# A change to a kernel

A Trainium2 kernel in raw Bass. Each change is traced through the code before it is run; then its result is given, and at the end why.

## The inputs

The reference program's inputs, by name, type and shape:

~~~text
r_dense: float32 [2048, 128]
ids: int32 [2048, 26]
tbl_0: float32 [1000, 128]
tbl_1: float32 [125000, 128]
tbl_2: float32 [1250, 128]
tbl_3: float32 [12500, 128]
tbl_4: float32 [1250, 128]
tbl_5: float32 [12500, 128]
tbl_6: float32 [1000, 128]
tbl_7: float32 [1000, 128]
tbl_8: float32 [1000, 128]
tbl_9: float32 [1000, 128]
tbl_10: float32 [12500, 128]
tbl_11: float32 [1250, 128]
tbl_12: float32 [1250, 128]
tbl_13: float32 [1000, 128]
tbl_14: float32 [12500, 128]
tbl_15: float32 [1000, 128]
tbl_16: float32 [12500, 128]
tbl_17: float32 [12500, 128]
tbl_18: float32 [1000, 128]
tbl_19: float32 [1250, 128]
tbl_20: float32 [1000, 128]
tbl_21: float32 [1000, 128]
tbl_22: float32 [1000, 128]
tbl_23: float32 [1250, 128]
tbl_24: float32 [1000, 128]
tbl_25: float32 [12500, 128]
W_top1: float32 [479, 512]
b_top1: float32 [512]
W_top2: float32 [512, 256]
b_top2: float32 [256]
W_top3: float32 [256, 1]
~~~

## The kernel

This version passes the check below.

~~~python
from contextlib import ExitStack
import concourse.bass as bass
from concourse import mybir
F32 = mybir.dt.float32
F32R = mybir.dt.float32r
BF16 = mybir.dt.bfloat16
I32 = mybir.dt.int32
U32 = mybir.dt.uint32
ALU = mybir.AluOpType
ACT = mybir.ActivationFunctionType
P = 128
LOG_P = 7
GROUP = 4
TILES = 2
FPB = 4
UNIT = 8
RING = 3
BUFS = 4
STAGE = 8 * P
TABLED = [6, 7, 8, 9, 20, 21, 22]
def feature_order(nemb):
    return [0] + [1 + f for f in range(nemb) if f not in TABLED] + [1 + f for f in TABLED]
def dlrm_tower(nc, dense, ids, tables, w1, w2, b2, w3, out):
    B = dense.shape[0]
    NEMB = len(tables)
    NF = NEMB + 1
    order = feature_order(NEMB)
    NT = len(TABLED)
    NG = NF - NT
    H1, H2 = w1.shape[2], w2.shape[1]
    PASSES = B // (P * TILES)
    NS = P * TILES
    TG = -(-NG // FPB)
    UNITS = P // (GROUP * UNIT)
    SHIFTS = (NF - 1) // 2
    ZC = 3
    ZR = NF * SHIFTS // ZC
    C1, O1, O2 = ZC + 1, H1 // P, H2 // P
    QS = NS // GROUP
    GT = P // GROUP
    TC = STAGE // P
    ROWS = [tables[f].shape[0] for f in TABLED]
    ids_t = ids.rearrange("(t p) f -> t p f", p=P)
    dense_t = dense.rearrange("(t p) d -> t p d", p=P)
    out_row = out.rearrange("b a -> a b")
    LAST = [("l1", 0), ("l1", 1), ("l2",), ("l3",)]
    LAG = 2
    TURN0, TURN1 = ([("turn", k, g) for g in range(TG)] for k in range(TILES))
    LOOKS = [("look", t) for t in range(NT)]
    FILLS = {
        "first": LOOKS + TURN0 + TURN1,
        "second": TURN0 + LOOKS + TURN1,
        "steady": TURN0 + LOOKS[:BUFS] + LAST[0:1] + LOOKS[BUFS:] + TURN1 + LAST[1:],
        "last": TURN0 + LOOKS + TURN1 + LAST,
    }
    assert len(FILLS["steady"]) % RING == 0
    def kind_of(i):
        return {0: "first", 1: "second", PASSES - 1: "last"}.get(i, "steady") if isinstance(i, int) else "steady"
    def fill_number(i, what):
        if isinstance(i, int) and i < LAG:
            return len(FILLS["first"]) * i + FILLS[kind_of(i)].index(what)
        before = len(FILLS["first"]) * LAG
        if isinstance(i, int) and i >= PASSES:
            return before + len(FILLS["steady"]) * (PASSES - LAG) + len(LAST) * (i - PASSES) + LAST.index(what)
        return (i - LAG) * len(FILLS["steady"]) + before + FILLS[kind_of(i)].index(what)
    def bank(i, what):
        if isinstance(i, int):
            return fill_number(i, what) % RING
        return (len(FILLS["first"]) * LAG + FILLS["steady"].index(what)) % RING
    with ExitStack() as ctx:
        def sb(name, shape, dt=F32):
            return ctx.enter_context(nc.sbuf_tensor(name, shape, dt))
        def psum(name, shape):
            return ctx.enter_context(nc.psum_tensor(name, shape, F32))
        def sem(name):
            return ctx.enter_context(nc.semaphore(name))
        idx = sb("idx", [P, TILES, NEMB], I32)
        emb = sb("emb", [P, TILES, NG, P])
        xt = sb("xt", [P, TILES, P, NF])
        ident = sb("ident", [P, P])
        row_of_int = sb("row_of_int", [P, TC], I32)
        row_of = sb("row_of", [P, TC])
        pick = sb("pick", [2 * NT, NT], BF16)
        ids_turned = sb("ids_turned", [2 * NT, B], BF16)
        table = sb("table", [P, NT, 2, TC, P], F32R)
        onehot = sb("onehot", [P, BUFS, TC, NS], F32R)
        zb = sb("zb", [P, GROUP * NF, QS])
        zs = sb("zs", [P, C1, NS])
        zs_hi = sb("zs_hi", [P, C1, NS], F32R)
        zs_lo = sb("zs_lo", [P, C1, NS], F32R)
        w1_hi = sb("w1_hi", [P, C1, H1], F32R)
        w1_lo = sb("w1_lo", [P, C1, H1], F32R)
        w2_hi = sb("w2_hi", [P, O1, H2], F32R)
        w2_lo = sb("w2_lo", [P, O1, H2], F32R)
        w3s = sb("w3s", [P, O2])
        b2s = sb("b2s", [P, O2])
        h1_hi = sb("h1_hi", [P, O1, NS], F32R)
        h1_lo = sb("h1_lo", [P, O1, NS], F32R)
        h2 = sb("h2", [P, O2, NS])
        yrow = h2[0:1, 0, :]
        ring = [psum(f"ring{r}", [P, 512]) for r in range(RING)]
        idb = psum("idb", [P, 2, NS])
        zps = [psum(f"zps{e}", [P, UNIT, P]) for e in range(2)]
        bounce = nc.dram_tensor("bounce", (GROUP, NF + 1, NF + SHIFTS, QS), F32, kind="Internal").ap()
        flat_zb = zb[:, :, :].rearrange("p m s -> p (m s)")
        IN_ZB = GROUP * NF * QS // STAGE
        stage = [zs[:, :, :].rearrange("p c s -> p (c s)")]
        stage += [flat_zb[:, x * STAGE:(x + 1) * STAGE] for x in range(IN_ZB)]
        NB_T = B // P
        ids_all = flat_zb[:, IN_ZB * STAGE:IN_ZB * STAGE + NB_T * NEMB].bitcast(I32).rearrange(
            "p (t f) -> p t f", f=NEMB)
        halves_int = h2[:, 0, 0:NB_T * 2 * NT].bitcast(I32).rearrange("p (t h) -> p t h", h=2 * NT)
        halves = h2[:, 1, 0:NB_T * 2 * NT].rearrange("p (t h) -> p t h", h=2 * NT)
        WPC = STAGE // H1
        PIECES = [("table", t) for t in range(NT)] + [("w2", 0)] + [("w1", c) for c in range(0, C1, WPC)]
        STAGE_OF = [n % len(stage) for n in range(len(PIECES))]
        def piece_before(n):
            return max([x for x in range(n) if STAGE_OF[x] == STAGE_OF[n]], default=None)
        consts_zero = sem("consts_zero")
        consts_made = sem("consts_made")
        stage_zero = sem("stage_zero")
        stage_loaded = [sem(f"stage_loaded{h}") for h in range(len(stage))]
        piece_hi = sem("piece_hi")
        piece_lo = sem("piece_lo")
        small_loaded = sem("small_loaded")
        ids_loaded = sem("ids_loaded")
        halves_step = sem("halves_step")
        ids_turned_full = sem("ids_turned_full")
        ids_turned_taken = sem("ids_turned_taken")
        bias_step = sem("bias_step")
        idx_ready = [sem(f"idx_ready{k}") for k in range(TILES)]
        dense_ready = [sem(f"dense_ready{k}") for k in range(TILES)]
        tile_opened = sem("tile_opened")
        gathered = [[sem(f"gathered{k}_{g}") for g in range(TG)] for k in range(TILES)]
        ring_full = sem("ring_full")
        ring_taken = sem("ring_taken")
        idb_opened = sem("idb_opened")
        idb_full = sem("idb_full")
        onehot_made = sem("onehot_made")
        z_full = [sem(f"z_full{e}") for e in range(2)]
        z_taken = [sem(f"z_taken{e}") for e in range(2)]
        sp_passed = sem("sp_passed")
        bounce_written = sem("bounce_written")
        bounce_read = sem("bounce_read")
        pool_written = sem("pool_written")
        pool_read = sem("pool_read")
        dense_placed = sem("dense_placed")
        zs_hi_made = sem("zs_hi_made")
        zs_lo_made = sem("zs_lo_made")
        h1_hi_made = sem("h1_hi_made")
        h1_lo_made = sem("h1_lo_made")
        h1_opened = sem("h1_opened")
        yrow_free = sem("yrow_free")
        def i_is(i, n):
            return isinstance(i, int) and i == n
        READ = []
        for shift in range(1, SHIFTS + 1):
            at = (shift - 1) * NF
            cuts = sorted({0, NF} | {c * ZR - at for c in range(ZC) if 0 < c * ZR - at < NF})
            READ += [(shift, a, b, (at + a) % ZR, (at + a) // ZR) for a, b in zip(cuts, cuts[1:])]
        READS = len(READ)
        WRITE = [(j, 0, NF) for j in range(GROUP)] + [(j, NF, NF + SHIFTS) for j in range(GROUP)]
        WRITES = len(WRITE)
        POOL_WRITES, POOL_READS = 2, 4
        def written_before(i):
            return 16 * (WRITES * i - (POOL_WRITES if i_is(i, PASSES) else 0))
        def read_before(i):
            return 16 * (READS * i - (POOL_READS if i_is(i, PASSES) else 0))
        def write_bounce(eng, writes, done):
            for j, m0, m1 in writes:
                eng.dma_start(bounce[j, 0:NF, m0:m1, :], zb[j * NF:(j + 1) * NF, j * NF:j * NF + m1 - m0, :]
                              ).then_inc(done, 16)
        def read_bounce(eng, reads, done):
            flat = bounce.rearrange("j n m s -> j (n m s)")
            step = (NF + SHIFTS + 1) * QS
            for shift, n0, n1, row, chunk in reads:
                diagonal = flat[:, shift * QS:shift * QS + NF * step].rearrange("j (n x) -> n j x", x=step)
                eng.dma_start(zs[row:row + n1 - n0, chunk, :].rearrange("n (j s) -> n j s", s=QS),
                              diagonal[n0:n1, :, 0:QS]).then_inc(done, 16)
        def turned(g):
            return range(g * FPB, min(NG, (g + 1) * FPB))
        PAIR_FILLS = -(-NT // 2)
        ZU = TILES * UNITS // 2
        def last_before(t):
            return max(x for x in range(NT) if x % BUFS == t % BUFS)
        block = ctx.enter_context(nc.Block())
        @block.sync
        def _(sp):
            def load_tile(i, k):
                t = TILES * i + k
                sp.dma_start(idx[:, k, :], ids_t[bass.ds(t, 1), :, :].rearrange("a p f -> p (a f)")
                             ).then_inc(idx_ready[k], 16)
                sp.dma_start(emb[:, k, 0, :], dense_t[bass.ds(t, 1), :, :].rearrange("a p d -> p (a d)")
                             ).then_inc(dense_ready[k], 16)
            for k in range(TILES):
                load_tile(0, k)
            sp.dma_start(ids_all, ids.rearrange("(t p) f -> p t f", p=P)).then_inc(ids_loaded, 16)
            sp.wait_ge(stage_zero, len(stage))
            for n, (kind, x) in enumerate(PIECES):
                if piece_before(n) is not None:
                    sp.wait_ge(piece_lo, piece_before(n) + 1)
                loaded, to = stage_loaded[STAGE_OF[n]], stage[STAGE_OF[n]]
                if kind == "table":
                    full = ROWS[x] // P
                    view = to.rearrange("p (c d) -> p c d", d=P)
                    sp.dma_start(view[:, 0:full, :], tables[TABLED[x]][0:full * P, :].rearrange("(c p) d -> p c d", p=P)
                                 ).then_inc(loaded, 16)
                    if ROWS[x] > full * P:
                        sp.dma_start(view[0:ROWS[x] - full * P, full, :], tables[TABLED[x]][full * P:ROWS[x], :]
                                     ).then_inc(loaded, 16)
                elif kind == "w2":
                    sp.dma_start(to.rearrange("p (c o) -> p c o", o=H2), w2.rearrange("(c p) o -> p c o", p=P)
                                 ).then_inc(loaded, 16)
                else:
                    sp.dma_start(to.rearrange("p (c o) -> p c o", o=H1), w1[:, x:x + WPC, :]
                                 ).then_inc(loaded, 16)
            sp.dma_start(w3s[:], w3).then_inc(small_loaded, 16)
            sp.dma_start(b2s[:], b2).then_inc(small_loaded, 16)
            def bounce_out(i, writes):
                for e in range(2):
                    sp.wait_ge(z_taken[e], ZU * i + ZU)
                    sp.sem_inc(sp_passed, 1)
                if not (isinstance(i, int) and i == 0):
                    sp.wait_ge(bounce_read, 16 * READS * i)
                    sp.sem_inc(sp_passed, 1)
                write_bounce(sp, writes, bounce_written)
            def bounce_in(i, reads):
                sp.wait_ge(bounce_written, written_before(i + 1))
                sp.sem_inc(sp_passed, 1)
                if i_is(i, PASSES - 1):
                    sp.wait_ge(pool_written, 16 * POOL_WRITES)
                if isinstance(i, int) and i == 0:
                    sp.wait_ge(bias_step, 1)
                else:
                    sp.wait_ge(zs_lo_made, i)
                read_bounce(sp, reads, bounce_read)
            def next_tile(i, k):
                sp.wait_ge(ring_full, fill_number(i, ("turn", k, TG - 1)) + 1)
                sp.sem_inc(sp_passed, 1)
                load_tile(i + 1, k)
            def one_pass(i):
                bounce_out(i - 1, WRITE)
                next_tile(i, 0)
                bounce_in(i - 1, READ)
                next_tile(i, 1)
            next_tile(0, 0)
            next_tile(0, 1)
            one_pass(1)
            with sp.Fori(LAG, PASSES - 1) as i:
                one_pass(i)
            bounce_out(PASSES - 2, WRITE)
            bounce_in(PASSES - 2, READ)
            bounce_out(PASSES - 1, WRITE[:-POOL_WRITES])
            bounce_in(PASSES - 1, READ[:-POOL_READS])
            sp.wait_ge(bounce_read, read_before(PASSES))
            sp.wait_ge(pool_read, 16 * POOL_READS)
        def piece_dmas(kind, x):
            return 2 if kind == "table" and ROWS[x] % P else 1
        def piece_loaded(n):
            return 16 * sum(piece_dmas(*PIECES[x]) for x in range(n + 1) if STAGE_OF[x] == STAGE_OF[n])
        def piece_split(kind, x):
            if kind == "table":
                return [table[:, x, h, :, :].rearrange("p c d -> p (c d)") for h in range(2)]
            if kind == "w2":
                return [w[:, :, :].rearrange("p c o -> p (c o)") for w in (w2_hi, w2_lo)]
            return [w[:, x:x + WPC, :].rearrange("p c o -> p (c o)") for w in (w1_hi, w1_lo)]
        @block.gpsimd
        def _(pool):
            def gather_tile(i, k):
                pool.wait_ge(idx_ready[k], 16 * i + 16)
                pool.sem_inc(tile_opened, 1)
                for g in range(TG):
                    for x in turned(g):
                        if x == 0:
                            continue
                        f = order[x] - 1
                        pool.indirect_dma_start(
                            emb[:, k, x, :], None, tables[f],
                            bass.IndirectOffsetOnAxis(ap=idx[:, k, f:f + 1].bitcast(U32), axis=0),
                        ).then_inc(gathered[k][g], 16)
            nc.gpsimd.memset(ident[:], 0.0).then_inc(consts_zero, 1)
            nc.gpsimd.memset(pick[:], 0.0).then_inc(consts_zero, 1)
            nc.gpsimd.iota(row_of_int[:], pattern=[[P, TC]], base=0, channel_multiplier=1).then_inc(consts_made, 1)
            pool.wait_ge(consts_zero, 2)
            nc.gpsimd.affine_select(out=ident[:], in_=ident[:], compare_op=ALU.not_equal, fill=1.0, base=0,
                                    pattern=[[-1, P]], channel_multiplier=1).then_inc(consts_made, 1)
            nc.gpsimd.affine_select(out=pick[:], in_=pick[:], compare_op=ALU.not_equal, fill=float(P), base=0,
                                    pattern=[[-1, NT]], channel_multiplier=1).then_inc(consts_zero, 1)
            pool.wait_ge(consts_zero, 3)
            nc.gpsimd.affine_select(out=pick[:], in_=pick[:], compare_op=ALU.not_equal, fill=1.0, base=-NT,
                                    pattern=[[-1, NT]], channel_multiplier=1).then_inc(consts_made, 1)
            for k in range(TILES):
                gather_tile(0, k)
            with pool.Fori(1, PASSES) as i:
                for k in range(TILES):
                    gather_tile(i, k)
            for e in range(2):
                pool.wait_ge(z_taken[e], ZU * PASSES)
            pool.wait_ge(bounce_read, 16 * READS * (PASSES - 1))
            write_bounce(pool, WRITE[-POOL_WRITES:], pool_written)
            pool.wait_ge(bounce_written, written_before(PASSES))
            pool.wait_ge(pool_written, 16 * POOL_WRITES)
            pool.wait_ge(zs_lo_made, PASSES - 1)
            read_bounce(pool, READ[-POOL_READS:], pool_read)
        def take_z(eng, copy, e, i, k, u):
            if k == 0 and u == e and not (isinstance(i, int) and i == 0):
                eng.wait_ge(bounce_written, 16 * WRITES * i)
            eng.wait_ge(z_full[e], ZU * i + (k * UNITS + u) // 2 + 1)
            s0 = k * GT + u * UNIT
            last = copy(zb[0:GROUP * NF, :, s0:s0 + UNIT],
                        zps[e][0:GROUP * NF, :, 0:GROUP * NF].rearrange("p g m -> p m g"))
            last.then_inc(z_taken[e], 1)
        @block.vector
        def _(dve):
            def make_onehot(i, t):
                dve.wait_ge(idb_full, PAIR_FILLS * i + t // 2 + 1)
                if t >= BUFS:
                    dve.wait_ge(ring_full, fill_number(i, ("look", t - BUFS)) + 1)
                elif not (isinstance(i, int) and i == 0):
                    dve.wait_ge(ring_full, fill_number(i - 1, ("look", last_before(t))) + 1)
                nc.vector.tensor_tensor(
                    onehot[:, t % BUFS, :, :],
                    idb[:, t % 2, :].unsqueeze(1).to_broadcast([P, TC, NS]),
                    row_of[:].unsqueeze(2).to_broadcast([P, TC, NS]),
                    ALU.is_equal).then_inc(onehot_made, 1)
            def split_h1(i, x):
                n = 2 * (i - LAG) + x + 1
                dve.wait_ge(h1_hi_made, n)
                nc.vector.scalar_tensor_tensor(
                    out=h1_lo[:, 2 * x:2 * x + 2, :].rearrange("p o s -> p (o s)"), in0=ring[bank(i, ("l1", x))][:],
                    scalar=0.0, in1=h1_hi[:, 2 * x:2 * x + 2, :].rearrange("p o s -> p (o s)").bitcast(F32),
                    op0=ALU.max, op1=ALU.subtract).then_inc(h1_lo_made, 1)
            def place_dense(i):
                dve.wait_ge(ring_taken, fill_number(i, ("turn", 1, TG - 1)) + 1)
                if not i_is(i, 0):
                    dve.wait_ge(zs_lo_made, i)
                for k in range(TILES):
                    nc.vector.tensor_copy(zs[:, ZC, :].rearrange("p (j k g) -> p k j g", j=GROUP, k=TILES)[:, k],
                                          xt[:, k, :, 0].rearrange("p (g j) -> p j g", j=GROUP)
                                          ).then_inc(dense_placed, 1)
            def split_zs(i):
                dve.wait_ge(zs_hi_made, i)
                nc.vector.tensor_tensor(zs_lo[:], zs[:], zs_hi[:].bitcast(F32), ALU.subtract).then_inc(zs_lo_made, 1)
            def piece_to_lo(n):
                hi, lo = piece_split(*PIECES[n])
                dve.wait_ge(piece_hi, n + 1)
                nc.vector.tensor_tensor(lo, stage[STAGE_OF[n]], hi.bitcast(F32), ALU.subtract).then_inc(piece_lo, 1)
            def one_pass(i, mlp, last):
                for t in range(BUFS, NT):
                    make_onehot(i, t)
                    if i_is(i, 0) and NT + t - BUFS < len(PIECES):
                        piece_to_lo(NT + t - BUFS)
                if i_is(i, 0):
                    dve.wait_ge(piece_lo, len(PIECES))
                    nc.vector.memset(zs[:], 1.0).then_inc(bias_step, 1)
                    dve.wait_ge(bias_step, 1)
                if not last:
                    if mlp:
                        split_h1(i, 0)
                    make_onehot(i + 1, 0)
                    make_onehot(i + 1, 1)
                take_z(dve, nc.vector.tensor_copy, 0, i, 0, 0)
                if not last:
                    make_onehot(i + 1, 2)
                    if mlp:
                        split_h1(i, 1)
                take_z(dve, nc.vector.tensor_copy, 0, i, 0, 2)
                if not last:
                    make_onehot(i + 1, 3)
                    if not i_is(i, 0):
                        split_zs(i)
                    place_dense(i)
                take_z(dve, nc.vector.tensor_copy, 0, i, 1, 0)
                take_z(dve, nc.vector.tensor_copy, 0, i, 1, 2)
                if last:
                    split_h1(i, 0)
                    split_h1(i, 1)
                    split_zs(i)
                    place_dense(i)
            for piece in stage:
                nc.vector.memset(piece[:, min(ROWS) // P * P:], 0.0).then_inc(stage_zero, 1)
            dve.wait_ge(ids_loaded, 16)
            for n, f in enumerate(TABLED):
                nc.vector.tensor_scalar(halves_int[:, :, n], ids_all[:, :, f], LOG_P, None,
                                        ALU.logical_shift_right).then_inc(halves_step, 1)
                nc.vector.tensor_scalar(halves_int[:, :, NT + n], ids_all[:, :, f], P - 1, None,
                                        ALU.bitwise_and).then_inc(halves_step, 1)
            dve.wait_ge(halves_step, 2 * NT)
            nc.vector.tensor_copy(halves, halves_int).then_inc(halves_step, 1)
            dve.wait_ge(consts_made, 3)
            nc.vector.tensor_copy(row_of[:], row_of_int[:]).then_inc(halves_step, 1)
            dve.wait_ge(halves_step, 2 * NT + 2)
            for n in range(NT):
                piece_to_lo(n)
                if n == 0 or n % 2 == 1:
                    make_onehot(0, (n + 1) // 2)
            one_pass(0, mlp=False, last=False)
            one_pass(1, mlp=False, last=False)
            with dve.Fori(LAG, PASSES - 1) as i:
                one_pass(i, mlp=True, last=False)
            one_pass(PASSES - 1, mlp=True, last=True)
            for x in range(2):
                split_h1(PASSES, x)
            split_zs(PASSES)
            for x in range(2):
                split_h1(PASSES + 1, x)
        @block.scalar
        def _(act):
            def take_turn(i, k, g):
                what = ("turn", k, g)
                fs = turned(g)
                act.wait_ge(ring_full, fill_number(i, what) + 1)
                if g == 0 and not i_is(i, 0):
                    act.wait_ge(dense_placed, TILES * i)
                nc.scalar.copy(xt[:, k, :, fs[0]:fs[-1] + 1],
                               ring[bank(i, what)][:, 0:len(fs) * P].rearrange("p (f s) -> p s f", f=len(fs))
                               ).then_inc(ring_taken, 1)
            def take_turns(i, k):
                for g in range(TG):
                    take_turn(i, k, g)
            def take_look(i, t):
                what = ("look", t)
                act.wait_ge(ring_full, fill_number(i, what) + 1)
                nc.scalar.copy(xt[:, :, :, NG + t], ring[bank(i, what)][:, 0:NS].rearrange("p (k s) -> p k s", k=TILES)
                               ).then_inc(ring_taken, 1)
            def take_l1(i, x):
                what = ("l1", x)
                act.wait_ge(ring_full, fill_number(i, what) + 1)
                nc.scalar.activation(h1_hi[:, 2 * x:2 * x + 2, :].rearrange("p o s -> p (o s)"),
                                     ring[bank(i, what)][:], ACT.Relu).then_inc(h1_hi_made, 1)
                act.wait_ge(h1_lo_made, 2 * (i - LAG) + x + 1)
                act.sem_inc(ring_taken, 1)
            def take_l2(i):
                what = ("l2",)
                act.wait_ge(ring_full, fill_number(i, what) + 1)
                act.wait_ge(yrow_free, 16 * (i - LAG) + 16)
                for o in range(O2):
                    last = nc.scalar.activation(h2[:, o, :], ring[bank(i, what)][:, o * NS:(o + 1) * NS], ACT.Relu,
                                                bias=b2s[:, o:o + 1])
                last.then_inc(ring_taken, 1)
            def take_l3(i):
                what = ("l3",)
                act.wait_ge(ring_full, fill_number(i, what) + 1)
                n = i - LAG
                nc.scalar.copy(yrow.rearrange("o (k g j) -> o j k g", k=TILES, j=GROUP),
                               ring[bank(i, what)][0:1, 0:NS].rearrange("o (j k g) -> o j k g", k=TILES, j=GROUP)
                               ).then_inc(ring_taken, 1)
                act.wait_ge(ring_taken, fill_number(i, what) + 1)
                act.dma_start(out_row[:, bass.ds(NS * n, NS)], yrow).then_inc(yrow_free, 16)
            def split_zs(i):
                act.wait_ge(bounce_read, read_before(i))
                if i_is(i, PASSES):
                    act.wait_ge(pool_read, 16 * POOL_READS)
                act.wait_ge(dense_placed, TILES * i)
                nc.scalar.copy(zs_hi[:], zs[:]).then_inc(zs_hi_made, 1)
            def piece_to_hi(n):
                act.wait_ge(stage_loaded[STAGE_OF[n]], piece_loaded(n))
                nc.scalar.copy(piece_split(*PIECES[n])[0], stage[STAGE_OF[n]]).then_inc(piece_hi, 1)
            def take_mlp(i, what):
                if what[0] == "l1":
                    take_l1(i, what[1])
                elif what[0] == "l2":
                    take_l2(i)
                else:
                    take_l3(i)
            def one_pass(i, mlp, last=False):
                if not i_is(i, 0):
                    take_turns(i, 0)
                for t in range(NT):
                    take_look(i, t)
                    if mlp and not last and t == BUFS - 1:
                        take_l1(i, 0)
                    if i_is(i, 0) and NT + t < len(PIECES):
                        piece_to_hi(NT + t)
                if i_is(i, 0):
                    take_turns(i, 0)
                if not last:
                    take_turns(i, 1)
                if i_is(i, 0):
                    act.wait_ge(bias_step, 1)
                take_z(act, nc.scalar.copy, 1, i, 0, 1)
                if mlp and not last:
                    take_l1(i, 1)
                take_z(act, nc.scalar.copy, 1, i, 0, 3)
                if last:
                    take_turns(i, 1)
                elif not i_is(i, 0):
                    split_zs(i)
                if mlp and not last:
                    take_l2(i)
                take_z(act, nc.scalar.copy, 1, i, 1, 1)
                if mlp and not last:
                    take_l3(i)
                take_z(act, nc.scalar.copy, 1, i, 1, 3)
                if last:
                    take_l1(i, 0)
                    take_l1(i, 1)
                    split_zs(i)
                    take_l2(i)
                    take_l3(i)
            for e in range(2):
                w = UNIT * P
                act.wait_ge(ids_turned_full, e + 1)
                nc.scalar.copy(ids_turned[:, e * w:(e + 1) * w], zps[e][0:2 * NT, :, :].rearrange("p t s -> p (t s)")
                               ).then_inc(ids_turned_taken, 1)
                if e == 0:
                    piece_to_hi(0)
                    piece_to_hi(1)
            for n in range(2, NT):
                piece_to_hi(n)
            act.sem_inc(yrow_free, 16)
            one_pass(0, mlp=False)
            one_pass(1, mlp=False)
            act.wait_ge(small_loaded, 32)
            with act.Fori(LAG, PASSES - 1) as i:
                one_pass(i, mlp=True)
            one_pass(PASSES - 1, mlp=True, last=True)
            for what in LAST:
                take_mlp(PASSES, what)
            split_zs(PASSES)
            for what in LAST:
                take_mlp(PASSES + 1, what)
            act.wait_ge(yrow_free, 16 * PASSES + 16)
        @block.tensor
        def _(pe):
            def open_bank(i, what):
                n = fill_number(i, what)
                if not isinstance(n, int) or n >= RING:
                    pe.wait_ge(ring_taken, n - RING + 1)
                return ring[bank(i, what)]
            def turn(i, k, g):
                ps = open_bank(i, ("turn", k, g))
                n = len([x for x in turned(g) if x > 0])
                pe.wait_ge(gathered[k][g], 16 * n * i + 16 * n)
                if g == 0:
                    pe.wait_ge(dense_ready[k], 16 * i + 16)
                for x, f in enumerate(turned(g)):
                    last = nc.tensor.transpose(ps[:, x * P:(x + 1) * P], emb[:, k, f, :], ident[:])
                last.then_inc(ring_full, 1)
            def broadcast_ids(i, pair):
                done = NT * i + 2 * pair
                if not isinstance(done, int) or done > 0:
                    pe.wait_ge(onehot_made, done)
                    pe.sem_inc(idb_opened, 1)
                for t in range(2 * pair, min(NT, 2 * pair + 2)):
                    last = nc.tensor.matmul(idb[:, t % 2, :], pick[:, t:t + 1].to_broadcast([2 * NT, P]), ids_turned[:, bass.ds(i * NS, NS)],
                                            start=True, stop=True)
                last.then_inc(idb_full, 1)
            def look_up(i, t):
                ps = open_bank(i, ("look", t))
                pe.wait_ge(onehot_made, NT * i + t + 1)
                for c in range(TC):
                    kk = min(P, ROWS[t] - c * P)
                    for h in range(2):
                        last = nc.tensor.matmul(ps[:, 0:NS], table[0:kk, t, h, c, :], onehot[0:kk, t % BUFS, c, :],
                                                start=(c == 0 and h == 0), stop=(c == TC - 1 and h == 1))
                last.then_inc(ring_full, 1)
            def products(i, k, u):
                e, nth = u % 2, (k * UNITS + u) // 2
                if not (isinstance(i, int) and i == 0 and nth == 0):
                    pe.wait_ge(z_taken[e], ZU * i + nth)
                for g in range(UNIT):
                    s = (u * UNIT + g) * GROUP
                    last = nc.tensor.matmul(
                        zps[e][0:GROUP * NF, g, 0:GROUP * NF], xt[:, k, s:s + GROUP, :].rearrange("p s f -> p (s f)"),
                        xt[:, k, s:s + GROUP, :].rearrange("p s f -> p (s f)"), start=True, stop=True)
                last.then_inc(z_full[e], 1)
            def split_product(ps, w_hi, w_lo, x_hi, x_lo, first, last_one):
                nc.tensor.matmul(ps, w_hi, x_hi, start=first, stop=False)
                nc.tensor.matmul(ps, w_hi, x_lo, start=False, stop=False)
                return nc.tensor.matmul(ps, w_lo, x_hi, start=False, stop=last_one)
            def layer1(i, x):
                ps = open_bank(i, ("l1", x))
                pe.wait_ge(zs_lo_made, i - LAG + 1)
                for o in range(2 * x, 2 * x + 2):
                    for c in range(C1):
                        kk = ZR + 1 if c == 0 else ZR if c < ZC else P
                        cols = slice(o * P, (o + 1) * P)
                        last = split_product(ps[:, (o % 2) * NS:(o % 2 + 1) * NS], w1_hi[0:kk, c, cols],
                                             w1_lo[0:kk, c, cols], zs_hi[0:kk, c, :], zs_lo[0:kk, c, :],
                                             c == 0, c == C1 - 1)
                last.then_inc(ring_full, 1)
            def layer2(i):
                ps = open_bank(i, ("l2",))
                for o in range(O2):
                    for c in range(O1):
                        if o == 0 and c % 2 == 0:
                            pe.wait_ge(h1_lo_made, 2 * (i - LAG) + c // 2 + 1)
                            pe.sem_inc(h1_opened, 1)
                        cols = slice(o * P, (o + 1) * P)
                        last = split_product(ps[:, o * NS:(o + 1) * NS], w2_hi[:, c, cols], w2_lo[:, c, cols],
                                             h1_hi[:, c, :], h1_lo[:, c, :], c == 0, c == O1 - 1)
                last.then_inc(ring_full, 1)
            def layer3(i):
                ps = open_bank(i, ("l3",))
                pe.wait_ge(ring_taken, fill_number(i, ("l2",)) + 1)
                for c in range(O2):
                    last = nc.tensor.matmul(ps[0:1, 0:NS], w3s[:, c:c + 1], h2[:, c, :],
                                            start=(c == 0), stop=(c == O2 - 1))
                last.then_inc(ring_full, 1)
            def layer(i, what):
                if what[0] == "l1":
                    layer1(i, what[1])
                elif what[0] == "l2":
                    layer2(i)
                else:
                    layer3(i)
            def one_pass(i, mlp, last):
                if not i_is(i, 0):
                    for g in range(TG):
                        turn(i, 0, g)
                for t in range(NT):
                    look_up(i, t)
                    if i_is(i, 0) and t % 2 == 0 and t + 2 < NT:
                        broadcast_ids(i, t // 2 + 1)
                    if not i_is(i, 0) and t % 2 == 1 and BUFS - 1 <= t < NT - 3:
                        broadcast_ids(i, (t + 3) // 2)
                    if mlp and not last and t == BUFS - 1:
                        layer(i, ("l1", 0))
                if not last:
                    broadcast_ids(i + 1, 0)
                if i_is(i, 0):
                    for g in range(TG):
                        turn(i, 0, g)
                if not last:
                    for g in range(TG):
                        turn(i, 1, g)
                pe.wait_ge(ring_taken, fill_number(i, (("turn", 0, TG - 1) if i_is(i, 0) else ("look", NT - 1))) + 1)
                products(i, 0, 0)
                products(i, 0, 1)
                if not last:
                    broadcast_ids(i + 1, 1)
                if mlp and not last:
                    layer(i, ("l1", 1))
                products(i, 0, 2)
                products(i, 0, 3)
                if mlp and not last:
                    layer(i, ("l2",))
                if last:
                    for g in range(TG):
                        turn(i, 1, g)
                pe.wait_ge(ring_taken, fill_number(i, ("turn", 1, TG - 1)) + 1)
                products(i, 1, 0)
                products(i, 1, 1)
                if not last:
                    broadcast_ids(i + 1, 2)
                    if mlp:
                        layer(i, ("l3",))
                products(i, 1, 2)
                products(i, 1, 3)
                if last:
                    for what in LAST:
                        layer(i, what)
            pe.wait_ge(consts_made, 3)
            pe.wait_ge(halves_step, 2 * NT + 2)
            for e in range(2):
                for t in range(UNIT):
                    last = nc.tensor.transpose(zps[e][0:2 * NT, t, :], halves[:, e * UNIT + t, :], ident[:])
                last.then_inc(ids_turned_full, 1)
                if e == 0:
                    pe.wait_ge(ids_turned_taken, 1)
                    broadcast_ids(0, 0)
            pe.wait_ge(ids_turned_taken, 2)
            one_pass(0, mlp=False, last=False)
            one_pass(1, mlp=False, last=False)
            with pe.Fori(LAG, PASSES - 1) as i:
                one_pass(i, mlp=True, last=False)
            one_pass(PASSES - 1, mlp=True, last=True)
            for i in (PASSES, PASSES + 1):
                for what in LAST:
                    layer(i, what)
def kernel(**inputs):
    import numpy as np
    import concourse.bacc as bacc
    from concourse.bass_utils import run_bass_kernel_spmd
    nc = bacc.Bacc("TRN2", target_bir_lowering=False, num_devices=1, dynamic_dma_scratch_size=8192)
    arrays = {}
    def dram(name, a):
        arrays[name] = np.ascontiguousarray(a)
        return nc.dram_tensor(name, arrays[name].shape, mybir.dt.from_np(arrays[name].dtype),
                              kind="ExternalInput").ap()
    ids = inputs["ids"]
    n = ids.shape[1] + 1
    order = feature_order(n - 1)
    w1 = np.asarray(inputs["W_top1"])
    pairs = n * (n - 1) // 2
    chunks = 3
    per = pairs // chunks
    w1_chunks = np.zeros((P, chunks + 1, w1.shape[1]), w1.dtype)
    for row in range(pairs):
        shift, a = row // n + 1, row % n
        b = (a + shift) % n
        lo, hi = min(order[a], order[b]), max(order[a], order[b])
        w1_chunks[row % per, row // per] = w1[lo * n - lo * (lo + 1) // 2 + hi - lo - 1]
    w1_chunks[per, 0] = np.asarray(inputs["b_top1"])
    w1_chunks[:, chunks] = w1[pairs:]
    args = dict(
        dense=dram("dense", inputs["r_dense"]), ids=dram("ids", ids),
        tables=[dram(f"tbl_{f}", inputs[f"tbl_{f}"]) for f in range(n - 1)],
        w1=dram("w1", w1_chunks),
        w2=dram("w2", inputs["W_top2"]),
        b2=dram("b2", np.asarray(inputs["b_top2"]).reshape(-1, P).T),
        w3=dram("w3", np.asarray(inputs["W_top3"]).reshape(-1, P).T),
    )
    out = nc.dram_tensor("scores", (ids.shape[0], 1), F32, kind="ExternalOutput").ap()
    dlrm_tower(nc, out=out, **args)
    r = run_bass_kernel_spmd(nc, [arrays], core_ids=[0])
    return r.results[0]["scores"]
~~~

## The check

Each version is built for the chip and then run in the instruction-level simulator with its race detector on. The run must end, and the outputs must be finite and agree with the reference within bounds. A version can fail by a data race, a semaphore race, a deadlock, NaN or inf, wrong values, a read of memory that it has not written, or a refusal by the build. The simulator fills memory that was never written with NaN and refuses most reads of bytes that still belong to an earlier tile. The race detector takes semaphore waits and drains, with what follows from them, as order. Queue order serves between TensorE's matmuls and transposes, except in the row-tile case below; on another engine it does not order a compute instruction's write after an earlier compute instruction's read, whatever the distance. It also counts as data races, when nothing orders them, two engines on one PSUM bank and 32-partition quadrant, reads included; two matmuls from different row tiles of one tiling mode into one bank and quadrant; and two Pool instructions in which different Q7 cores both read or both write the same 16 partitions, the cores being counted from each operand's start partition. A wait on an engine's compute instruction covers its earlier compute instructions. Most reads of SBUF or PSUM bytes last written under another tensor's name are refused, padding included.

## Change 1, to the kernel above

~~~diff
--- before.py
+++ after.py
@@ -47,12 +47,16 @@
     LAG = 2
     TURN0, TURN1 = ([("turn", k, g) for g in range(TG)] for k in range(TILES))
     LOOKS = [("look", t) for t in range(NT)]
+    OPEN = TURN0[:RING] + LOOKS[:1] + TURN0[RING:]
     FILLS = {
         "first": LOOKS + TURN0 + TURN1,
-        "second": TURN0 + LOOKS + TURN1,
-        "steady": TURN0 + LOOKS[:BUFS] + LAST[0:1] + LOOKS[BUFS:] + TURN1 + LAST[1:],
-        "last": TURN0 + LOOKS + TURN1 + LAST,
+        "second": OPEN + LOOKS[1:] + TURN1,
+        "steady": OPEN + LOOKS[1:BUFS] + LAST[0:1] + LOOKS[BUFS:] + TURN1 + LAST[1:],
+        "last": OPEN + LOOKS[1:] + TURN1,
     }
+    TAIL = [(PASSES + n, what) for n, what in (
+        (-1, LAST[0]), (-1, LAST[1]), (-1, LAST[2]), (0, LAST[0]), (-1, LAST[3]), (0, LAST[1]), (0, LAST[2]),
+        (1, LAST[0]), (0, LAST[3]), (1, LAST[1]), (1, LAST[2]), (1, LAST[3]))]
     assert len(FILLS["steady"]) % RING == 0
     def kind_of(i):
         return {0: "first", 1: "second", PASSES - 1: "last"}.get(i, "steady") if isinstance(i, int) else "steady"
@@ -60,8 +64,8 @@
         if isinstance(i, int) and i < LAG:
             return len(FILLS["first"]) * i + FILLS[kind_of(i)].index(what)
         before = len(FILLS["first"]) * LAG
-        if isinstance(i, int) and i >= PASSES:
-            return before + len(FILLS["steady"]) * (PASSES - LAG) + len(LAST) * (i - PASSES) + LAST.index(what)
+        if isinstance(i, int) and (i, what) in TAIL:
+            return before + len(FILLS["steady"]) * (PASSES - 1 - LAG) + len(FILLS["last"]) + TAIL.index((i, what))
         return (i - LAG) * len(FILLS["steady"]) + before + FILLS[kind_of(i)].index(what)
     def bank(i, what):
         if isinstance(i, int):
@@ -162,6 +166,9 @@
         WRITE = [(j, 0, NF) for j in range(GROUP)] + [(j, NF, NF + SHIFTS) for j in range(GROUP)]
         WRITES = len(WRITE)
         POOL_WRITES, POOL_READS = 2, 4
+        late_zs = emb[:, 0, :, :].rearrange("p f d -> p (f d)")[:, 0:C1 * NS].rearrange("p (c s) -> p c s", s=NS)
+        def zs_of(i):
+            return late_zs if i_is(i, PASSES - 1) else zs
         def written_before(i):
             return 16 * (WRITES * i - (POOL_WRITES if i_is(i, PASSES) else 0))
         def read_before(i):
@@ -170,12 +177,12 @@
             for j, m0, m1 in writes:
                 eng.dma_start(bounce[j, 0:NF, m0:m1, :], zb[j * NF:(j + 1) * NF, j * NF:j * NF + m1 - m0, :]
                               ).then_inc(done, 16)
-        def read_bounce(eng, reads, done):
+        def read_bounce(eng, i, reads, done):
             flat = bounce.rearrange("j n m s -> j (n m s)")
             step = (NF + SHIFTS + 1) * QS
             for shift, n0, n1, row, chunk in reads:
                 diagonal = flat[:, shift * QS:shift * QS + NF * step].rearrange("j (n x) -> n j x", x=step)
-                eng.dma_start(zs[row:row + n1 - n0, chunk, :].rearrange("n (j s) -> n j s", s=QS),
+                eng.dma_start(zs_of(i)[row:row + n1 - n0, chunk, :].rearrange("n (j s) -> n j s", s=QS),
                               diagonal[n0:n1, :, 0:QS]).then_inc(done, 16)
         def turned(g):
             return range(g * FPB, min(NG, (g + 1) * FPB))
@@ -231,9 +238,11 @@
                     sp.wait_ge(pool_written, 16 * POOL_WRITES)
                 if isinstance(i, int) and i == 0:
                     sp.wait_ge(bias_step, 1)
+                elif i_is(i, PASSES - 1):
+                    sp.wait_ge(bias_step, 2)
                 else:
                     sp.wait_ge(zs_lo_made, i)
-                read_bounce(sp, reads, bounce_read)
+                read_bounce(sp, i, reads, bounce_read)
             def next_tile(i, k):
                 sp.wait_ge(ring_full, fill_number(i, ("turn", k, TG - 1)) + 1)
                 sp.sem_inc(sp_passed, 1)
@@ -300,8 +309,8 @@
             write_bounce(pool, WRITE[-POOL_WRITES:], pool_written)
             pool.wait_ge(bounce_written, written_before(PASSES))
             pool.wait_ge(pool_written, 16 * POOL_WRITES)
-            pool.wait_ge(zs_lo_made, PASSES - 1)
-            read_bounce(pool, READ[-POOL_READS:], pool_read)
+            pool.wait_ge(bias_step, 2)
+            read_bounce(pool, PASSES - 1, READ[-POOL_READS:], pool_read)
         def take_z(eng, copy, e, i, k, u):
             if k == 0 and u == e and not (isinstance(i, int) and i == 0):
                 eng.wait_ge(bounce_written, 16 * WRITES * i)
@@ -332,15 +341,15 @@
                     op0=ALU.max, op1=ALU.subtract).then_inc(h1_lo_made, 1)
             def place_dense(i):
                 dve.wait_ge(ring_taken, fill_number(i, ("turn", 1, TG - 1)) + 1)
-                if not i_is(i, 0):
+                if not i_is(i, 0) and not i_is(i, PASSES - 1):
                     dve.wait_ge(zs_lo_made, i)
                 for k in range(TILES):
-                    nc.vector.tensor_copy(zs[:, ZC, :].rearrange("p (j k g) -> p k j g", j=GROUP, k=TILES)[:, k],
+                    nc.vector.tensor_copy(zs_of(i)[:, ZC, :].rearrange("p (j k g) -> p k j g", j=GROUP, k=TILES)[:, k],
                                           xt[:, k, :, 0].rearrange("p (g j) -> p j g", j=GROUP)
                                           ).then_inc(dense_placed, 1)
             def split_zs(i):
                 dve.wait_ge(zs_hi_made, i)
-                nc.vector.tensor_tensor(zs_lo[:], zs[:], zs_hi[:].bitcast(F32), ALU.subtract).then_inc(zs_lo_made, 1)
+                nc.vector.tensor_tensor(zs_lo[:], zs_of(i - 1)[:, :, :], zs_hi[:].bitcast(F32), ALU.subtract).then_inc(zs_lo_made, 1)
             def piece_to_lo(n):
                 hi, lo = piece_split(*PIECES[n])
                 dve.wait_ge(piece_hi, n + 1)
@@ -373,9 +382,9 @@
                 take_z(dve, nc.vector.tensor_copy, 0, i, 1, 0)
                 take_z(dve, nc.vector.tensor_copy, 0, i, 1, 2)
                 if last:
-                    split_h1(i, 0)
-                    split_h1(i, 1)
-                    split_zs(i)
+                    dve.wait_ge(ring_full, fill_number(i, ("turn", 0, TG - 1)) + 1)
+                    nc.vector.memset(late_zs, 1.0).then_inc(bias_step, 1)
+                    dve.wait_ge(bias_step, 2)
                     place_dense(i)
             for piece in stage:
                 nc.vector.memset(piece[:, min(ROWS) // P * P:], 0.0).then_inc(stage_zero, 1)
@@ -399,11 +408,11 @@
             with dve.Fori(LAG, PASSES - 1) as i:
                 one_pass(i, mlp=True, last=False)
             one_pass(PASSES - 1, mlp=True, last=True)
-            for x in range(2):
-                split_h1(PASSES, x)
-            split_zs(PASSES)
-            for x in range(2):
-                split_h1(PASSES + 1, x)
+            for i, what in TAIL:
+                if what[0] == "l1":
+                    split_h1(i, what[1])
+                if what == LAST[1] and i <= PASSES:
+                    split_zs(i + 1)
         @block.scalar
         def _(act):
             def take_turn(i, k, g):
@@ -415,8 +424,8 @@
                 nc.scalar.copy(xt[:, k, :, fs[0]:fs[-1] + 1],
                                ring[bank(i, what)][:, 0:len(fs) * P].rearrange("p (f s) -> p s f", f=len(fs))
                                ).then_inc(ring_taken, 1)
-            def take_turns(i, k):
-                for g in range(TG):
+            def take_turns(i, k, gs=range(TG)):
+                for g in gs:
                     take_turn(i, k, g)
             def take_look(i, t):
                 what = ("look", t)
@@ -452,7 +461,7 @@
                 if i_is(i, PASSES):
                     act.wait_ge(pool_read, 16 * POOL_READS)
                 act.wait_ge(dense_placed, TILES * i)
-                nc.scalar.copy(zs_hi[:], zs[:]).then_inc(zs_hi_made, 1)
+                nc.scalar.copy(zs_hi[:], zs_of(i - 1)[:, :, :]).then_inc(zs_hi_made, 1)
             def piece_to_hi(n):
                 act.wait_ge(stage_loaded[STAGE_OF[n]], piece_loaded(n))
                 nc.scalar.copy(piece_split(*PIECES[n])[0], stage[STAGE_OF[n]]).then_inc(piece_hi, 1)
@@ -465,9 +474,11 @@
                     take_l3(i)
             def one_pass(i, mlp, last=False):
                 if not i_is(i, 0):
-                    take_turns(i, 0)
+                    take_turns(i, 0, range(RING))
                 for t in range(NT):
                     take_look(i, t)
+                    if not i_is(i, 0) and t == 0:
+                        take_turns(i, 0, range(RING, TG))
                     if mlp and not last and t == BUFS - 1:
                         take_l1(i, 0)
                     if i_is(i, 0) and NT + t < len(PIECES):
@@ -475,10 +486,12 @@
                 if i_is(i, 0):
                     take_turns(i, 0)
                 if not last:
-                    take_turns(i, 1)
+                    take_turns(i, 1, range(RING))
                 if i_is(i, 0):
                     act.wait_ge(bias_step, 1)
                 take_z(act, nc.scalar.copy, 1, i, 0, 1)
+                if not last:
+                    take_turns(i, 1, range(RING, TG))
                 if mlp and not last:
                     take_l1(i, 1)
                 take_z(act, nc.scalar.copy, 1, i, 0, 3)
@@ -492,12 +505,6 @@
                 if mlp and not last:
                     take_l3(i)
                 take_z(act, nc.scalar.copy, 1, i, 1, 3)
-                if last:
-                    take_l1(i, 0)
-                    take_l1(i, 1)
-                    split_zs(i)
-                    take_l2(i)
-                    take_l3(i)
             for e in range(2):
                 w = UNIT * P
                 act.wait_ge(ids_turned_full, e + 1)
@@ -515,11 +522,10 @@
             with act.Fori(LAG, PASSES - 1) as i:
                 one_pass(i, mlp=True)
             one_pass(PASSES - 1, mlp=True, last=True)
-            for what in LAST:
-                take_mlp(PASSES, what)
-            split_zs(PASSES)
-            for what in LAST:
-                take_mlp(PASSES + 1, what)
+            for i, what in TAIL:
+                take_mlp(i, what)
+                if what == LAST[1] and i <= PASSES:
+                    split_zs(i + 1)
             act.wait_ge(yrow_free, 16 * PASSES + 16)
         @block.tensor
         def _(pe):
@@ -607,10 +613,13 @@
                     layer3(i)
             def one_pass(i, mlp, last):
                 if not i_is(i, 0):
-                    for g in range(TG):
+                    for g in range(RING):
                         turn(i, 0, g)
                 for t in range(NT):
                     look_up(i, t)
+                    if not i_is(i, 0) and t == 0:
+                        for g in range(RING, TG):
+                            turn(i, 0, g)
                     if i_is(i, 0) and t % 2 == 0 and t + 2 < NT:
                         broadcast_ids(i, t // 2 + 1)
                     if not i_is(i, 0) and t % 2 == 1 and BUFS - 1 <= t < NT - 3:
@@ -623,11 +632,14 @@
                     for g in range(TG):
                         turn(i, 0, g)
                 if not last:
-                    for g in range(TG):
+                    for g in range(RING):
                         turn(i, 1, g)
                 pe.wait_ge(ring_taken, fill_number(i, (("turn", 0, TG - 1) if i_is(i, 0) else ("look", NT - 1))) + 1)
                 products(i, 0, 0)
                 products(i, 0, 1)
+                if not last:
+                    for g in range(RING, TG):
+                        turn(i, 1, g)
                 if not last:
                     broadcast_ids(i + 1, 1)
                 if mlp and not last:
@@ -648,9 +660,6 @@
                         layer(i, ("l3",))
                 products(i, 1, 2)
                 products(i, 1, 3)
-                if last:
-                    for what in LAST:
-                        layer(i, what)
             pe.wait_ge(consts_made, 3)
             pe.wait_ge(halves_step, 2 * NT + 2)
             for e in range(2):
@@ -666,9 +675,8 @@
             with pe.Fori(LAG, PASSES - 1) as i:
                 one_pass(i, mlp=True, last=False)
             one_pass(PASSES - 1, mlp=True, last=True)
-            for i in (PASSES, PASSES + 1):
-                for what in LAST:
-                    layer(i, what)
+            for i, what in TAIL:
+                layer(i, what)
 def kernel(**inputs):
     import numpy as np
     import concourse.bacc as bacc
~~~

### Trace

1. Hunks in order.
 - FILLS: OPEN moves look 0 behind three tile-0 turns. "last" loses the LAST fills, and TAIL lists 12 (pass, fill) pairs for passes PASSES-1, PASSES and PASSES+1.
 - fill_number: tail entries are numbered after the "last" fills.
 - late_zs is a view of emb tile 0, and zs_of(PASSES-1) returns it.
 - read_bounce takes i. bounce_in and Pool wait bias_step 2 for the final batch.
 - Vector: place_dense drops a wait for the last pass. split_zs reads zs_of(i-1). The last-pass block swaps three splits for a memset of late_zs. The closing calls become a loop over TAIL.
 - Scalar: turns are cut into ranges 0..RING and RING..TG, the last block is removed, and a TAIL loop is added.
 - TensorE: the same cuts, and a TAIL loop.

2. Sizes. TABLED reaches 22 and ids_turned is filled by 2 x 8 x 128 = 2048 columns, so B = 2048 and PASSES = 8. With 26 tables, NF = 27, NG = 20, NT = 7, TG = 5, SHIFTS = 13, ZR = 117, C1 = 4 and NS = 256. The argument on passes below holds for any PASSES.

3. Does the fill order in code equal the numbering? "first" is 17 long, "second" 17, and "steady" is 6+3+1+3+5+3 = 21, divisible by 3. "last" is 17. Pass 7 starts at 34 + 5*21 = 139 and ends at 155; the tail starts at 34 + 21*5 + 17 = 156. TensorE in pass i issues turns 0..2, look 0, turns 3 and 4, look 1 and onward, then l1_0 after t = 3. That matches OPEN + LOOKS[1:BUFS] + LAST[0:1]. TURN1 comes as three, then two, before l1_1, so the numbers match. Scalar takes fills in the same sequence. Pass 7 runs all five TURN1 fills after products(0,3), again in order.

4. Can the split TURN1 block itself? TensorE issues turn(1,0..2), waits for the last look to be taken (turn(0,4) in pass 0), and runs products 0 and 1. It then opens turn(1,3), needing turn(1,0) taken. Scalar has taken turns 0..2 before `take_z(act, nc.scalar.copy, 1, i, 0, 1)`, which needs only product 1. It then takes turns 3 and 4. Vector's make_onehot(i+1, 2) needs broadcast_ids(i+1,1), which follows those turns and needs nothing later from Vector. place_dense waits for turn(1,4), which is taken independently of it. No cycle. As for xt tile 1 being overwritten under a reader, Scalar's take_z for (i-1, 1, 3) already waited on the last product of the previous pass, and matmuls complete in program order.

5. Is late_zs free and written? emb holds 20*128 = 2560 values per tile and partition, and the view uses 4*256 = 1024 on 128 partitions under the same name. The final load of emb tile 0 is for pass 7. Vector waits `ring_full, fill_number(i, ("turn", 0, TG - 1)) + 1` = 145, which follows TensorE's waits on dense_ready and every gather and all tile-0 transposes. The memset covers the view. place_dense then waits bias_step 2, and SP and Pool wait bias_step 2 before their DMA reads land in it. Row 117 of chunk 0 keeps 1.0 for the bias. Clean.

6. bias_step waits: level 1 is given in pass 0 and level 2 in pass 7, both by Vector. The old waits for 1 are met by the first increment alone. Clean.

7. Count the zs splits, since one was removed. Passes 1..6 run split_zs(i) through `elif not i_is(i, 0): split_zs(i)` on Scalar and the twin on Vector. That gives zs_hi_made = 6 and zs_lo_made = 6, covering batches 0..5. split_zs(i) handles batch i-1: it waits read_before(i) and reads zs_of(i-1). In the old code pass 7 ran split_zs(7) for batch 6, and split_zs(8) came later for batch 7. The diff deletes split_zs(7) from both last blocks. What replaces it?

8. Both TAIL loops say `if what == LAST[1] and i <= PASSES: split_zs(i + 1)`. At (7, l1_1) the call is split_zs(8); at (8, l1_1) it is split_zs(9). No call of split_zs(7) remains, so batch 6, which SP reads into zs, is never split.

9. Run it by hand.
 - TensorE (7,l1_0) and (7,l1_1): `pe.wait_ge(zs_lo_made, i - LAG + 1)` asks for 6, met.
 - Scalar takes both. Vector's split_h1(7,0) and split_h1(7,1) wait h1_hi_made 11 and 12, met.
 - Scalar split_zs(8): read_before(8), pool_read 64 and dense_placed 16 are all reachable, because SP's and Pool's final reads depend only on bias_step 2 and the bounce writes. It copies late_zs to zs_hi and zs_hi_made becomes 7.
 - Vector split_zs(8): `dve.wait_ge(zs_hi_made, i)` asks for 8. The value is 7. Vector stops.
 - TensorE (7,l2): h1_lo_made 11 and 12 are there, so it runs. Scalar takes it.
 - TensorE (8,l1_0): wait zs_lo_made >= 7, value 6. TensorE stops.
 - Scalar passes (7,l2) and waits for ring_full of (8,l1_0), fill number 159, so the wait is for 160. It never comes.
 - The only remaining increment of zs_hi_made is Scalar's split_zs(9), behind (8,l1_0) and (8,l1_1).
 The circle is Vector on Scalar, Scalar on TensorE, TensorE on Vector's zs_lo_made.

10. Could another wait or increment rescue it? zs_hi_made is raised only in Scalar's split_zs and zs_lo_made only in Vector's. Even past this point, split_zs(9) would wait read_before(9) = 16*READS*9, more than all the reads issued. A second dead end confirms the index is wrong.

11. Does a race come first? Scalar's write of zs_hi in split_zs(8) follows its wait on ring_full for (7,l1_1), which covers the readers of zs_hi. h1 buffers in (7,l1_*) are rewritten after Scalar took l2 of pass 6. PSUM banks in the tail are opened on ring_taken n - 2, and take_l1 raises ring_taken only after h1_lo_made, so both readers are finished. bounce writes for batch 7 wait bounce_read for batch 6. None found. New operands are plain SBUF fp32 views of ordinary engines and DMAs, legal.

12. Weighing: the missing split_zs(7) and the off-by-one waits stop the run on every schedule, while the early part of the program looks ordered. The skipped batch would also give wrong values, but the run never reaches its end. The forecast is a hang in the tail, with Vector waiting for zs_hi_made 8 at value 7.

Verdict before the run: it deadlocks (chance of passing: 3 in 100).

### Result

The version deadlocked.

~~~text
DeadlockException: Deadlock detected!
simulate(): machine quiescent with 47 timeline(s) still parked — deadlock:
  core 0 I-1142: parked on SemWait { wait: SyncWait { sync_type: semaphore, id: 133, ant_name: Some("ring_full"), wait_mode: sem_ge_imm, wait_value: Some(160), wait_reg: None }, receive_overhead_ns: 8 }
  core 0 I-2591: parked on SemWait { wait: SyncWait { sync_type: semaphore, id: 149, ant_name: Some("zs_lo_made"), wait_mode: sem_ge_imm, wait_value: Some(7), wait_reg: None }, receive_overhead_ns: 29 }
~~~

## Trying a fix

Steps 8 and 9 found it. The message's `ring_full` 160 is Scalar's wait for (8, l1_0); its `zs_lo_made` 7 is TensorE's. The slip is `split_zs(i + 1)` in both TAIL loops. The repair must split batches 6 and 7, so both calls need `split_zs(i)`.

~~~diff
--- before.py
+++ after.py
@@ -413,5 +413,5 @@
                     split_h1(i, what[1])
                 if what == LAST[1] and i <= PASSES:
-                    split_zs(i + 1)
+                    split_zs(i)
         @block.scalar
         def _(act):
@@ -526,5 +526,5 @@
                 take_mlp(i, what)
                 if what == LAST[1] and i <= PASSES:
-                    split_zs(i + 1)
+                    split_zs(i)
             act.wait_ge(yrow_free, 16 * PASSES + 16)
         @block.tensor
~~~

The calls become `split_zs(7)` and `split_zs(8)`, raising both counts to 7 and 8 before layer 1 of passes 8 and 9. The first reads `zs`, the second `late_zs`. Each overwrite follows the previous layer 1 through `ring_full`, and `dense_placed` 14 and 16 are reachable. The remaining risk is a race in the newly reached tail, or between the early `place_dense(7)` and the batch 6 work; the orders traced for both hold, so a pass is likely. Chance of passing: 88 in 100.

The patched version passed the check.

The patched version passed the check but was not run on a chip. The pass confirms that both edited calls together end the hang, and that no race or wrong value showed in the newly reached tail. Neither edit was run alone. The patch cures the fault: batch 6 is now split and batch 7 follows in its place. It adds no wait, keeps `late_zs` and the interleaved TAIL order, and the code shows no further place to mend.

## Why change 1 failed

The rule comes from the code: a wait for a count needs that many increments that do not themselves depend on the wait. `split_zs(n)` handles batch n-1 and makes Vector wait `zs_hi_made` for n, so its argument must grow by one with every call on either engine.

Before the change, `split_zs(i)` in both last blocks supplied 7, and `split_zs(PASSES)` supplied 8. A chip would hang too. The Trainium skill's "Debugging Trainium Hangs" names unsatisfiable semaphore waits as a usual cause.

The trace in hindsight. The forecast was right, by the real cause. Steps 7, 8 and 9 decided the case, and they hold. Recounted: the tail starts at 34 + 105 + 17 = 156, fill (8, l1 0) is 159, and `read_before(9)` is 16*READS*9, more than is issued. One sentence in step 4 says too much: `take_z(act, nc.scalar.copy, 1, i, 0, 1)` does not need only product 1. It also waits `bounce_written` for 16 * WRITES * i after pass 0, and in pass 0 Scalar waits `bias_step` first. The bounce writes hang on work of earlier passes and `bias_step` on Vector's start of pass 0, so the closing of step 4 stands. Step 2 used the table count of 26, which the inputs show, and 2048 rows were inferred from the width copied into `ids_turned`. The waits in the message agree with the counts derived from them. The first result reports no race before the hang, and the patched version's pass supports the closings in steps 4, 5 and 11. Step 12's wrong values for batch 6 were not seen in a run, since the failing version never ended.

To carry over. When a per-pass call is moved out of a pass body into a tail loop, list the arguments it receives across all passes and the tail, and compare each semaphore's running count with the value that the call waits for.
